# A change to a kernel

A Trainium2 kernel in raw Bass. Each change is traced through the code before it is run; then its result is given, and at the end why.

## The kernel

This version passes the check below. Parts that the changes do not touch are left out, as marked.

~~~python
import numpy as np
from contextlib import ExitStack, contextmanager
import concourse.bass as bass
from concourse import mybir
F32 = mybir.dt.float32
BF16 = mybir.dt.bfloat16
I32 = mybir.dt.int32
ALU = mybir.AluOpType
ACT = mybir.ActivationFunctionType
AX = mybir.AxisListType
P = 128
XF = 256
EF = 96
BIG = 1e30
LN_EPS = 1e-5
PAD_NODE = 1 << 20
GROUP = 28
TAPER = (14, 7, 7)
SLOTS = 4
class Shapes:
    def __init__(self, nodes, edges):
        self.N, self.E = nodes, edges
        self.NT = -(-nodes // (14 * P)) * 14
        self.NP = self.NT * P
        self.ET = -(-edges // (32 * P)) * 32
        self.EP = self.ET * P
        self.EA = -(-edges // P)
        self.EAP = self.EA * P
        body = self.EA - sum(TAPER)
        sizes = [body % GROUP] * (body % GROUP > 0) + [GROUP] * (body // GROUP) + list(TAPER)
        self.groups = []
        for n, size in enumerate(sizes):
            self.groups.append(Group(n, sum(sizes[:n]), size, sizes))
class Group:
    def __init__(self, n, first, size, sizes):
        self.n, self.first, self.size, self.end = n, first, size, first + size
        self.slot, self.use = n % SLOTS, n // SLOTS
        self.landed = 16 * sum(sizes[n % SLOTS:n + 1:SLOTS])
@contextmanager
def stage(nc, tag):
    used = []
    def sem(name):
        used.append(nc.alloc_semaphore(f"{tag}_{name}"))
        return used[-1]
    with ExitStack() as c:
        yield c, sem
    nc.clear_and_free_semaphores(used)
    nc.all_engine_barrier()
class Chain:
    def __init__(self, eng, sem):
        self.eng, self.sem, self.n = eng, sem, 0
    def __call__(self, ins):
        ins.then_inc(self.sem, 1)
        self.n += 1
        self.eng.wait_ge(self.sem, self.n)
def attention(nc, s, layer, H, keep, dr, io):
    EA = s.EA
    W = XF + 2 * H
    V = XF + H
    D = XF // H
    HP = H * P
# ... lines 62 to 68 stand in the diff
        pb = lambda n: c.enter_context(nc.psum_tensor(f"{n}{layer}", [P, 512], F32))
        rows = sb("rows_", [P, SLOTS, GROUP, W])
        ad = sb("ad_", [P, EA, H])
        own = sb("own_", [P, W])
        z = sb("z_", [P, GROUP, H])
        zm = sb("zm_", [P, GROUP, H])
        fw = sb("fw_", [P, H, GROUP])
        fa = sb("fa_", [P, H])
        fade = sb("fade_", [P, H])
        before = sb("before_", [P, V])
        diag = sb("diag_", [P, H, P])
        flows = sb("flows_", [P, H, P])
        flowsT = sb("flowsT_", [P, H, P])
        top = sb("top_", [P, H])
# ... lines 83 to 89 stand in the diff
        lower = flows[:, 0, :]
        gath_in = [sem(f"gath_in{i}") for i in range(SLOTS)]
        stored = [sem(f"stored{i}") for i in range(SLOTS)]
# ... lines 93 to 103 stand in the diff
            if layer == 1:
                sp.dma_start(nat, runs(io["dst"][0:s.EAP])).then_inc(nat_in, 16)
                sp.dma_start(nat_prev, runs(io["dst_prev"][0:s.EAP])).then_inc(nat_in, 16)
            sp.wait_ge(keep["first_out"], 16 * s.NT * layer)
# ... lines 108 to 114 stand in the diff
        def _(p):
            p.indirect_dma_start(out=own[:, :], out_offset=None, in_=table,
                                 in_offset=bass.IndirectOffsetOnAxis(ap=keep["dst0"][:, 0:1], axis=0)).then_inc(own_in, 16)
            for g in groups:
                if layer == 1 and g.n == SLOTS - 1:
# ... lines 120 to 126 stand in the diff
                        out=rows[:, g.slot, k, :], out_offset=None, in_=table,
                        in_offset=bass.IndirectOffsetOnAxis(ap=keep["src"][:, e:e + 1], axis=0),
                    ).then_inc(gath_in[g.slot], 16)
            for i in range(SLOTS):
                p.wait_ge(stored[i], 16 * len(groups[i::SLOTS]))
            p.indirect_dma_start(out=fix[:, :], out_offset=None, in_=rows_out,
                                 in_offset=bass.IndirectOffsetOnAxis(ap=keep["head"][:, 0:1], axis=0)).then_inc(fix_in, 16)
            p.wait_ge(fixed, 1)
            p.indirect_dma_start(out=rows_out, out_offset=bass.IndirectOffsetOnAxis(ap=keep["head"][:, 0:1], axis=0),
                                 in_=fix[:, :], in_offset=None).then_inc(keep["sums_out"], 16)
        @block.tensor
        def _(pe):
            if layer == 1:
                pe.wait_ge(ends_ready, 1)
                pe.matmul(pB[:, 0:P], keep["ones"][:, :], diag[:, 0, :], start=True, stop=True).then_inc(ends_spread, 1)
            pe.wait_ge(tops_ready, 1)
            pe.matmul(pB[:, 0:HP], keep["ones"][:, :], diag[:, :, :].rearrange("p h q -> p (h q)"),
                      start=True, stop=True).then_inc(tops_spread, 1)
            pe.wait_ge(flows_ready, 2)
            for h in range(H):
# ... lines 147 to 153 stand in the diff
                          skip_group_check=True)
                mm = pe.matmul(pO[:, XF + h:XF + h + 1], flowsT[:, h, :], ends[:, XF + h:XF + h + 1], start=True, stop=True,
                               skip_group_check=True)
            mm.then_inc(carried, 1)
        @block.scalar
        def _(a):
            for g in groups:
                here = rows[:, g.slot, 0:g.size, :]
                a.wait_ge(zm_ready, g.n + 1)
                a.activation(here[:, :, XF:V], zm[:, 0:g.size, :], ACT.Exp).then_inc(w_ready, 1)
                if g.n:
# ... lines 165 to 175 stand in the diff
            a.wait_ge(flows_turned, 1)
            a.activation(flowsT[:, :, :].rearrange("p h q -> p (h q)"), pT[:, 0:HP], ACT.Copy).then_inc(flows_copied, 1)
        @block.vector
        def _(v):
            link = Chain(v, vec)
            def prepare():
                chain = Chain(v, ready)
                same, off = keep["same"], keep["off"]
                v.wait_ge(nat_in, 32)
                chain(v.tensor_tensor(same[:, :], nat, nat_prev, ALU.is_equal))
                chain(v.tensor_copy(small[:, 0:1], nat[:, EA - 1:EA]))
                chain(v.tensor_scalar(diag[:, 0, :], keep["ident"][:, :], small[:, 0:1], None, ALU.mult))
                v.sem_inc(ends_ready, 1)
                chain(v.tensor_tensor_scan(lead[:, 1:EA], same[:, 1:EA], same[:, 1:EA], 1.0, ALU.mult, ALU.min))
                chain(v.tensor_reduce(small[:, 1:2], lead[:, 1:EA], AX.X, ALU.add))
                chain(v.scalar_tensor_tensor(out=keep["head"][:, :], in0=keep["pidx"][:, :], scalar=float(EA), in1=small[:, 1:2],
                                             op0=ALU.mult, op1=ALU.add))
                chain(v.memset(same[:, 0:1], 0.0))
                chain(v.tensor_scalar(off[:, 0:EA], same[:, :], -1.0, BIG, ALU.add, ALU.mult))
                chain(v.memset(off[:, EA:EA + 1], -BIG))
                chain(v.tensor_scalar(lower, keep["iota"][:, :], keep["pidx"][:, :], None, ALU.is_lt))
                chain(v.tensor_copy(small[:, 2:3], nat[:, 0:1]))
                v.wait_ge(ends_spread, 1)
                chain(v.scalar_tensor_tensor(out=keep["flow"][:, :], in0=pB[:, 0:P], scalar=small[:, 2:3], in1=lower,
                                             op0=ALU.is_equal, op1=ALU.mult))
                chain(v.tensor_scalar(keep["flow"][:, :], keep["flow"][:, :], -1.0, BIG, ALU.add, ALU.mult))
                v.sem_inc(prepared, 1)
            def destination_scores():
                v.wait_ge(first_in, 16)
                v.wait_ge(own_in, 16)
                link(v.tensor_copy(ad[:, 0, :], own[:, V:W]))
                for h in range(H):
                    link(v.tensor_tensor_scan(ad[:, :, h], keep["same"][:, :], ad[:, :, h], 0.0, ALU.mult, ALU.add))
            def maxima(g):
                here, n = rows[:, g.slot, 0:g.size, :], g.size
                prev = rows[:, groups[g.n - 1].slot, groups[g.n - 1].size - 1, :]
                v.wait_ge(gath_in[g.slot], g.landed)
                link(v.tensor_tensor(z[:, 0:n, :], here[:, :, XF:V], ad[:, g.first:g.end, :], ALU.add))
                link(v.scalar_tensor_tensor(out=z[:, 0:n, :], in0=z[:, 0:n, :], scalar=0.2, in1=z[:, 0:n, :],
                                            op0=ALU.mult, op1=ALU.max))
                for h in range(H):
                    start = prev[:, V + h:V + h + 1] if g.n else -BIG
                    link(v.tensor_tensor_scan(fw[:, h, 0:n], keep["off"][:, g.first:g.end], z[:, 0:n, h], start, ALU.add, ALU.max))
                for h in range(H):
                    link(v.tensor_tensor_scan(here[:, ::-1, V + h], keep["off"][:, g.first + 1:g.end + 1][:, ::-1],
                                              fw[:, h, 0:n][:, ::-1], -BIG, ALU.add, ALU.max))
                v.tensor_tensor(zm[:, 0:n, :], z[:, 0:n, :], here[:, :, V:W], ALU.subtract).then_inc(zm_ready, 1)
                if g.n:
                    v.scalar_tensor_tensor(out=fa[:, :], in0=prev[:, V:W], scalar=keep["off"][:, g.first:g.first + 1],
                                           in1=here[:, 0, V:W], op0=ALU.add, op1=ALU.subtract).then_inc(fa_ready, 1)
            def weigh(g):
                here = rows[:, g.slot, 0:g.size, :]
                v.wait_ge(w_ready, g.n + 1)
                for k in range(0, by_vector[g.n], 4):
# ... lines 230 to 246 stand in the diff
                    e = g.first + k
                    if k < n:
# ... lines 249 to 263 stand in the diff
            destination_scores()
            for g in groups:
                maxima(g)
                if g is last:
                    done = Chain(v, vec_t)
                    v.tensor_tensor(diag[:, :, :], keep["ident"][:, :].unsqueeze(1).to_broadcast([P, H, P]),
                                    rows[:, g.slot, g.size - 1, V:W].unsqueeze(2).to_broadcast([P, H, P]), ALU.mult).then_inc(tops_ready, 1)
                weigh(g)
                chain_rows(g)
            v.wait_ge(tops_spread, 1)
            done(v.tensor_tensor(flows[:, :, :], pB[:, 0:HP].rearrange("p (h q) -> p h q", h=H),
                                 keep["flow"][:, :].unsqueeze(1).to_broadcast([P, H, P]), ALU.add))
            done(v.tensor_reduce(top[:, :], flows[:, :, :], AX.X, ALU.max))
            v.wait_ge(fix_in, 16)
            done(v.tensor_tensor(new[:, :], fix[:, V:W], top[:, :], ALU.max))
            v.tensor_tensor(flows[:, :, :], flows[:, :, :], new[:, :].unsqueeze(2).to_broadcast([P, H, P]),
                            ALU.subtract).then_inc(exponents, 1)
            v.tensor_tensor(old[:, :], fix[:, V:W], new[:, :], ALU.subtract).then_inc(exponents, 1)
            v.wait_ge(exponents, 2)
            done(v.tensor_copy(fix[:, V:W], new[:, :]))
            v.wait_ge(flows_ready, 2)
            done(v.tensor_tensor(fix[:, 0:XF].rearrange("p (h d) -> p h d", h=H), fix[:, 0:XF].rearrange("p (h d) -> p h d", h=H),
                                 old[:, :].unsqueeze(2).to_broadcast([P, H, D]), ALU.mult))
            done(v.tensor_tensor(fix[:, XF:V], fix[:, XF:V], old[:, :], ALU.mult))
            v.wait_ge(carried, 1)
            v.tensor_tensor(fix[:, 0:V], fix[:, 0:V], pO[:, 0:V], ALU.add).then_inc(fixed, 1)
            v.wait_ge(fixed, 1)
class At:
    def __init__(self, turn, k, per=2):
        self.turn, self.k, self.per = turn, k, per
        self.n = turn * per + k
        self.par = k % 2
        self.slot = k % per
        self.half = turn + k // per
    def plus(self, d):
        return At(self.turn, self.k + d, self.per)
def steps(eng, first, loop_first, loop_end, end, step, per=2):
    for n in range(first, loop_first):
        step(At(0, n, per), n)
    turns = max(0, (loop_end - loop_first) // per)
    if turns:
        with eng.Fori(0, turns) as turn:
            for k in range(per):
                step(At(turn, loop_first + k, per), None)
    for n in range(loop_first + per * turns, end):
        step(At(0, n, per), n)
def edge_chains(nc, s, io, dr, keep):
    NT, NP, ET = s.NT, s.NP, s.ET
    JB = 14
    NBL = NT // JB
    COUNTS = 3
    EW = s.EP // P
    G = next(g for g in range(16, 0, -1) if EW % g == 0)
    GB = G // 2
    BW = EW // 2
    BLOCKS = s.EP // 2
    NS = s.NT // 2
    HID = io["w1"].shape[1]
    HC = HID // P
    GF = io["u"].shape[1]
    N2 = 2 * P
    XB = 3
    NG = EW // G
    BUFS = 3
    with stage(nc, "edge_chains") as (c, sem):
        sb = lambda n, sh, dt=F32: c.enter_context(nc.sbuf_tensor(n, sh, dt))
        last_all = sb("last_all", [P, ET])
        ea = sb("ea", [P, BUFS, G, EF])
        duo = sb("duo", [P, 2, 2, GB, EF])
        run = sb("run", [P, BUFS, GB, 2, EF])
        begin = sb("begin_e", [P, 2, EF])
        last_run = sb("last_run", [P, 2, EF])
        nat = sb("nat", [P, EW], I32)
        nat_prev = sb("nat_prev", [P, EW], I32)
        same = sb("same_e", [P, EW])
        joins = sb("joins", [P, BW])
        parts_off = sb("parts_off", [P, BW])
        cut = sb("cut_e", [P, 2])
        count_i = sb("count_i", [P, EW], I32)
        place = last_all[:, 0:EW]
# ... lines 344 to 358 left out
        carry = sb("carry_e", [P, 2, EF])
        fix = keep["als"][:, :, :].rearrange("p j h -> p (j h)")[:, 0:2 * EF].rearrange("p (m f) -> p m f", m=2)
        pU = [c.enter_context(nc.psum_tensor(f"pU{i}", [P, 512], F32)) for i in range(3)]
        pE = pU[0][0:EF, :].rearrange("p (m e) -> p m e", m=4)
        pC = pU[1][:, 0:2 * EF].rearrange("p (m f) -> p m f", m=2)
        pB = pU[2][:, 0:HC]
# ... lines 365 to 375 left out
        end = sb("end", [P, NT])
# ... lines 377 to 384 left out
        rows = sb("dst_rows", [P, 2, JB, P], I32)
# ... lines 386 to 401 left out
        pT = c.enter_context(nc.psum_tensor("pT_pre", [P, 2, N2], F32))
        pH = [c.enter_context(nc.psum_tensor(f"pH{i}", [P, 512], F32)) for i in range(4)]
# ... lines 404 to 412 left out
        nat_in, counted, masked, chained = sem("nat_in"), sem("counted"), sem("masked"), sem("chained")
# ... lines 414 to 423 left out
        block = c.enter_context(nc.Block())
        LAST = (NG - 1) % BUFS
        eav = io["ea"].rearrange("(p e) f -> p e f", p=P)
        runv = dr["rows"][0:BLOCKS, :].rearrange("(p b) f -> p b f", p=P)
# ... lines 428 to 441 left out
        def _(sp):
# ... lines 443 to 457 left out
            for q in range(2):
                sp.dma_start(dr["rows"][BLOCKS + q * P:BLOCKS + (q + 1) * P, :],
                             begin[:, :, :].rearrange("p m f -> p (m f)")).then_inc(blank_out, 16)
            for g in range(NG):
                if g == NG - 1:
                    sp.wait_ge(chained, 2 * GB * g + GB)
                    sp.dma_start(runv[:, g * GB:g * GB + GB // 2, :], run[:, g % BUFS, 0:GB // 2, :, :]
                                 .rearrange("p b m f -> p b (m f)")).then_inc(stored[g % BUFS], 16)
                    sp.wait_ge(chained, 2 * GB * (g + 1))
                    sp.dma_start(runv[:, g * GB + GB // 2:(g + 1) * GB, :], run[:, g % BUFS, GB // 2:GB, :, :]
                                 .rearrange("p b m f -> p b (m f)")).then_inc(stored[g % BUFS], 16)
                    continue
# ... lines 470 to 472 left out
                sp.wait_ge(chained, 2 * GB * (g + 1))
# ... lines 474 to 486 left out
        def _(a):
            def statistics(n):
# ... lines 489 to 492 left out
                for t in range(2):
                    a.activation(junk[:, t, :], x[:, q, t, :], ACT.Copy, accum_out=total[:, q, t:t + 1]).then_inc(totals, 1)
                a.wait_ge(totals, 4 * n + 2)
                a.activation(mean[:, q, :], total[:, q, :], ACT.Copy, scale=-1.0 / XF).then_inc(means, 1)
# ... lines 497 to 510 left out
            def turned_rows(n):
# ... lines 512 to 514 left out
                a.activation(hT[:, n % 2, :, :], pT[:, :, :], ACT.Copy).then_inc(t_copied, 1)
# ... lines 516 to 533 left out
            for i, (c0, w) in enumerate(SPREADS):
                a.wait_ge(spread, i + 1)
                a.activation(last_all[:, c0:c0 + w], pU[i % 2][:, 0:w], ACT.Copy).then_inc(spread_copied, 1)
# ... lines 537 to 558 left out
        def _(g):
# ... lines 560 to 571 left out
            for b in range(NBL):
# ... lines 573 to 575 left out
                for q in range(JB):
                    g.indirect_dma_start(
                        out=rows[:, b % 2, q, :], out_offset=None, in_=tiles_of("dst"),
# ... lines 579 to 585 left out
            g.indirect_dma_start(out=fix[:, :, :].rearrange("p m f -> p (m f)"), out_offset=None, in_=dr["rows"],
                                 in_offset=bass.IndirectOffsetOnAxis(ap=head_i[:, 0:1], axis=0)).then_inc(fix_in, 16)
            g.wait_ge(fixed, 2)
            g.indirect_dma_start(out=dr["rows"], out_offset=bass.IndirectOffsetOnAxis(ap=head_i[:, 0:1], axis=0),
                                 in_=fix[:, :, :].rearrange("p m f -> p (m f)"), in_offset=None).then_inc(keep["fix_out"], 16)
        @block.tensor
        def _(pe):
            pe.wait_ge(w_in, 16 * 4)
            for k in range(HC):
                mm = pe.matmul(pB[:, k:k + 1], w1u[:, k * P:(k + 1) * P], u0[:, :], start=True, stop=True,
# ... lines 596 to 603 left out
            def counts(n):
                if n == TURN_AT:
                    pe.wait_ge(end_ready, 1)
                    pe.transpose(pU[0][0:NT, 0:P], end[:, :], keep["ident"][:, :]).then_inc(end_turned, 1)
# ... lines 608 to 613 left out
            def turn(n):
# ... lines 615 to 617 left out
                for t in range(2):
                    for i in range(2):
                        mm = pe.transpose(pT[:, i, t * P:(t + 1) * P], hrow[:, n % 2, t, i * P:(i + 1) * P], keep["ident"][:, :])
# ... lines 621 to 646 left out
            for m in range(2):
                mm = pe.transpose(pC[:, m, :], carryT[:, m, 0:P], keep["ident"][0:EF, 0:EF])
            mm.then_inc(back, 1)
        @block.vector
        def _(v):
# ... lines 652 to 660 left out
            v.tensor_tensor(same[:, :], nat[:, :], nat_prev[:, :], ALU.is_equal).then_inc(masked, 1)
            v.memset(joins[:, 0:1], 0.0).then_inc(masked, 1)
            v.wait_ge(masked, 5)
            v.tensor_tensor(joins[:, 1:BW], same[:, 1:EW - 1:2], same[:, 2:EW:2], ALU.mult).then_inc(masked, 1)
            v.tensor_scalar(cut[:, 0:1], same[:, 0:1], -1.0, BIG, ALU.add, ALU.mult).then_inc(masked, 1)
            v.tensor_scalar(cut[:, 1:2], same[:, EW - 1:EW], -1.0, BIG, ALU.add, ALU.mult).then_inc(masked, 1)
# ... lines 667 to 682 left out
            def edges_of_tile(b):
                js = slice(b * JB, (b + 1) * JB)
                v.wait_ge(rows_in[b % 2], 16 * JB * (b // 2 + 1))
                v.tensor_tensor(le[:, :, :], rows[:, b % 2, :, :], node[:, js].unsqueeze(2).to_broadcast([P, JB, P]),
# ... lines 687 to 690 left out
            def ends():
                done(v.scalar_tensor_tensor(out=end[:, :], in0=full_i[:, :], scalar=float(P), in1=part[:, :],
                                            op0=ALU.mult, op1=ALU.add))
                v.sem_inc(end_ready, 1)
                done(v.tensor_scalar(endm[:, :], end[:, :], -1.0, 0.0, ALU.add, ALU.max))
# ... lines 696 to 709 left out
            def blocks_of_nodes():
                cnt = keep["cnt"]
                done(v.tensor_tensor(first_f[:, :], end[:, :], cnt[:, :], ALU.subtract))
                done(v.tensor_copy(keep["gather"][:, 1, :], first_f[:, :]))
                done(v.tensor_copy(half_i[:, 1, :], end[:, :]))
# ... lines 715 to 725 left out
                done(v.tensor_tensor(keep["first"][:, :], at_row[:, :], beyond[:, :], ALU.add))
# ... lines 727 to 729 left out
                done(v.scalar_tensor_tensor(out=lone[:, 1, :], in0=half[:, 1, :], scalar=-2.0, in1=end[:, :],
# ... lines 731 to 734 left out
            def heads_of_runs():
                link = Chain(v, headed)
                v.wait_ge(counted, 3)
                link(v.scalar_tensor_tensor(out=place[:, 1:EW], in0=same[:, 1:EW], scalar=float(EW), in1=count_i[:, 1:EW],
# ... lines 739 to 751 left out
                link(v.tensor_tensor(whole[:, 0:1], whole[:, 0:1], same[:, 0:1], ALU.mult))
# ... lines 753 to 773 left out
            def pairs_of_edges(g):
                v.wait_ge(ea_in[g % BUFS], 16 * (g // BUFS + 1))
                if g >= 2:
                    v.wait_ge(chained, 2 * GB * (g - 1))
                for m, op in enumerate((ALU.add, ALU.max)):
                    v.tensor_tensor(duo[:, g % 2, m, :, :], ea[:, g % BUFS, 0:G:2, :], ea[:, g % BUFS, 1:G:2, :],
                                    op).then_inc(paired, 1)
            pairs_of_edges(0)
            for e in range(BW):
# ... lines 783 to 785 left out
                if k == 0 and g == 1:
                    v.wait_ge(bias_ready, 1)
                    v.tensor_tensor(b1[:, :], b1[:, :], pB[:, :], ALU.add).then_inc(bias_added, 1)
# ... lines 789 to 796 left out
                for m, (by, op0, op1) in enumerate(((joins, ALU.mult, ALU.add), (parts_off, ALU.add, ALU.max))):
                    before = begin[:, m, :] if e == 0 else run[:, (e - 1) // GB % BUFS, (e - 1) % GB, m, :]
                    if e:
                        v.wait_ge(chained, 2 * e + m - 1)
                    v.scalar_tensor_tensor(out=run[:, g % BUFS, k, m, :], in0=before, scalar=by[:, e:e + 1],
                                           in1=duo[:, g % 2, m, k, :], op0=op0, op1=op1).then_inc(chained, 1)
# ... lines 803 to 806 left out
            v.wait_ge(chained, 2 * BW)
            v.tensor_scalar(last_run[:, 0, :], run[:, LAST, GB - 1, 0, :], same[:, EW - 1:EW], None,
# ... lines 809 to 821 left out
            v.tensor_copy(carry[:, :, :], pC[:, :, :]).then_inc(masked, 1)
            v.wait_ge(masked, 13)
            v.wait_ge(fix_in, 16)
            v.scalar_tensor_tensor(out=fix[:, 0, :], in0=carry[:, 0, :], scalar=same[:, 0:1], in1=fix[:, 0, :],
                                   op0=ALU.mult, op1=ALU.add).then_inc(fixed, 1)
            v.scalar_tensor_tensor(out=fix[:, 1, :], in0=carry[:, 1, :], scalar=cut[:, 0:1], in1=fix[:, 1, :],
# ... lines 828 to 835 left out
def node_mlp(nc, s, io, dr, keep):
    NT, NS = s.NT, s.NT // 2
    HID = io["w1"].shape[1]
    HC = HID // P
    H = 4
# ... lines 841 to 843 left out
    R = 3 * EF - 2 * P
    EA = s.EA
    BACK = 6
    with stage(nc, "node_mlp") as (c, sem):
        sb = lambda n, sh, dt=F32: c.enter_context(nc.sbuf_tensor(n, sh, dt))
        pb = lambda n: c.enter_context(nc.psum_tensor(n, [P, 512], F32))
# ... lines 850 to 883 left out
        zeros = sb("zeros", [P, EA])
        dst0 = sb("dst0", [P, 1], I32)
        pF0, pM2, pG, pGo = pb("pF0"), pb("pM2"), pb("pG_"), pb("pGo")
        pF1 = pG
        pM1 = [pb(f"pM1{i}") for i in range(4)]
# ... lines 889 to 911 left out
        block = c.enter_context(nc.Block())
# ... lines 913 to 918 left out
        def all_steps(eng, step, first=-1):
            steps(eng, first, LOOP, LOOP_END, NS + 1, step)
        @block.sync
        def _(sp):
# ... lines 923 to 926 left out
            def step(at, n):
# ... lines 928 to 936 left out
                prev = at.plus(-1)
                if n is None or n >= 1:
                    sp.wait_ge(x1b_ready, prev.n + 1)
                    sp.dma_start(tile2(x1v, prev.n), x1b[:, prev.par, :, :]).then_inc(x1_out[prev.par], 16)
                    sp.wait_ge(go_copied, prev.n * 2 + 3)
                    sp.dma_start(tile2(gv, prev.n), grow[:, prev.par, :, :]).then_inc(g_out[prev.par], 16)
# ... lines 943 to 951 left out
            for h in range(H):
                sp.dma_start(first1[:, h * EA:(h + 1) * EA], zeros[:, :]).then_inc(zeros_out, 16)
# ... lines 954 to 963 left out
        def _(g):
# ... lines 965 to 971 left out
            def last_pairs(n):
                for t in range(2):
                    g.indirect_dma_start(
                        out=agg[:, n % 2, t, :], out_offset=None, in_=dr["rows"],
                        in_offset=bass.IndirectOffsetOnAxis(ap=keep["gather"][:, 0, 2 * n + t:2 * n + t + 1], axis=0),
                    ).then_inc(agg_in[n % 2], 16)
            def scores_to_edges(n):
                for j in range(2 * n, 2 * n + 2):
                    g.wait_ge(ald_ready, j + 1)
                    g.indirect_dma_start(
                        out=dr["first1"], out_offset=bass.IndirectOffsetOnAxis(ap=keep["first"][:, j:j + 1], axis=0),
# ... lines 983 to 999 left out
        def _(pe):
# ... lines 1001 to 1008 left out
            def step(at, n):
                nxt, prev = at.plus(1), at.plus(-1)
                mlp = n is None or 0 <= n < NS
                if mlp:
                    pe.wait_ge(t_copied, at.n + 2)
                    pe.wait_ge(m1_added, at.n * KK + 2)
                    for h in range(2):
                        for kk in range(KK):
                            rows = slice(kk * R, (kk + 1) * R)
                            pe.matmul(pM1[kk][:, h * N2:(h + 1) * N2], w1r[rows, h, :], fT[rows, at.par, 2, :],
# ... lines 1019 to 1021 left out
                if n is None or n >= 1:
                    pe.wait_ge(h1_ready, prev.n * 2 + 2)
# ... lines 1024 to 1039 left out
                if n is None or n >= 1:
                    pe.wait_ge(gt_copied, prev.n + 2)
# ... lines 1042 to 1045 left out
                for t in range(2):
                    if n == 1 and t == 0:
                        pe.wait_ge(projected, 1)
                    if n is None or n >= 1:
                        pe.wait_ge(go_copied, prev.n * 2 + (t + 1))
# ... lines 1051 to 1066 left out
        def _(a):
# ... lines 1068 to 1079 left out
            def step(at, n):
                nxt, prev = at.plus(1), at.plus(-1)
                mlp = n is None or 0 <= n < NS
                if n is None or n >= 1:
                    roots(prev, 1)
# ... lines 1085 to 1088 left out
                if n is None or n >= 1:
                    normal(prev, 1, x1[:, prev.par, :, :], h1[:, :, :], h1_ready)
# ... lines 1091 to 1109 left out
        def _(v):
# ... lines 1111 to 1187 left out
            def step(at, n):
                nxt, prev = at.plus(1), at.plus(-1)
# ... lines 1190 to 1192 left out
                if back:
                    result(prev, None if n is None else n - 1)
# ... lines 1195 to 1199 left out
                if back:
                    inverse(prev, 1)
# ... lines 1202 to 1210 left out
                if back:
                    v.wait_ge(gt_ready, prev.n + 1)
# ... lines 1213 to 1220 left out
                if back:
                    for t in range(2):
                        v.wait_ge(go_ready, prev.n * 2 + (t + 1))
                        if t == 0 and (n is None or n >= 3):
                            v.wait_ge(g_out[prev.par], prev.half * 16)
                        v.tensor_copy(keep["ald"][:, bass.ds(prev.n * 2 + t, 1), :].rearrange("p o h -> p (o h)"),
                                      pGo[:, XF + H:WG]).then_inc(ald_ready, 1)
                        v.tensor_copy(keep["als"][:, bass.ds(prev.n * 2 + t, 1), :].rearrange("p o h -> p (o h)"),
                                      pGo[:, XF:XF + H])
                        if n is not None and t == 0 and prev.n == 0:
                            v.wait_ge(g1b_in, 16)
                            v.wait_ge(g1b_filled, 1)
                        v.tensor_tensor(grow[:, prev.par, t, :], pGo[:, 0:WG], g1b[:, :], ALU.add).then_inc(go_copied, 1)
                        if t == 0 and (n is None or n + 2 < NS):
                            joined_edges(at.plus(2), None if n is None else n + 2)
                if back:
                    biased(prev, None if n is None else n - 1)
# ... lines 1238 to 1259 left out
class Shares:
    def __init__(self, nc, c, sem, s, layer, H, keep, dr):
        self.s, self.H, self.keep = s, H, keep
        self.W = XF + 2 * H
        self.CH = 2 * PER
        self.rows = dr[f"sums{layer}"]
        sb = lambda n, sh: c.enter_context(nc.sbuf_tensor(f"{n}_c{layer}", sh, F32))
# ... lines 1267 to 1271 left out
        self.layer = layer
    def gather(self, g, n):
        for u in range(2):
            j = 2 * n + u
            g.indirect_dma_start(
                out=self.acc[:, n // PER % 2, j % self.CH, :], out_offset=None, in_=self.rows,
# ... lines 1278 to 1280 left out
        s, H, keep = self.s, self.H, self.keep
# ... lines 1282 to 1286 left out
        H, js = self.H, slice(ch * self.CH, (ch + 1) * self.CH)
# ... lines 1288 to 1299 left out
        H, js = self.H, slice(ch * self.CH, (ch + 1) * self.CH)
        ga, gb, den = self.shares[:, 0, js, :], self.shares[:, 1, js, :], self.den[:, :, :]
        both = self.shares[:, :, js, :].rearrange("p m j h -> p m (j h)")
# ... lines 1303 to 1307 left out
def close_first(nc, s, H, io, dr, keep):
    NT, NS = s.NT, s.NT // 2
# ... lines 1310 to 1312 left out
    BUFS = 4
    with stage(nc, "close_first") as (c, sem):
        sb = lambda n, sh, dt=F32: c.enter_context(nc.sbuf_tensor(f"{n}_c1", sh, dt))
        pb = lambda n: c.enter_context(nc.psum_tensor(f"{n}_c1", [P, 512], F32))
# ... lines 1317 to 1326 left out
        pT = [pb("pT0"), pb("pT1")]
        pO = [c.enter_context(nc.psum_tensor(f"pO{i}_c1", [P, 2, 512], F32)) for i in range(2)]
# ... lines 1329 to 1334 left out
        block = c.enter_context(nc.Block())
# ... lines 1336 to 1339 left out
        def _(sp):
            sp.dma_start(wg[:, :, :], dr["wg2"]).then_inc(w_in, 16)
            for n in range(NS + 2):
                if n < BUFS:
                    sp.dma_start(hrow[:, n, :, :], hv[n][:, :, 0:XF]).then_inc(own_in[n], 16)
                elif n < NS:
# ... lines 1346 to 1353 left out
        def _(g):
# ... lines 1355 to 1357 left out
            for n in range(NS):
# ... lines 1359 to 1362 left out
                for j in (2 * n, 2 * n + 1):
                    g.indirect_dma_start(
                        out=dr["first2"], out_offset=bass.IndirectOffsetOnAxis(ap=keep["first"][:, j:j + 1], axis=0),
                        in_=keep["ald"][:, j, 0:1], in_offset=None).then_inc(keep["first_out"], 16)
        @block.tensor
        def _(pe):
            pe.wait_ge(w_in, 16)
            for n in range(1, NS + 2):
                m = n - 1
                if m < NS:
# ... lines 1373 to 1375 left out
                    for i in range(2):
                        for u in range(2):
                            mm = pe.transpose(pT[m % 2][:, i * N2 + u * P:i * N2 + (u + 1) * P],
# ... lines 1379 to 1381 left out
                if m >= 0:
# ... lines 1383 to 1385 left out
                    for u in range(2):
                        for i in range(2):
                            mm = pe.matmul(pO[m % 2][:, u, 0:WG], h2T[:, m % 2, i, u * P:(u + 1) * P], wg[:, i, :],
# ... lines 1389 to 1391 left out
        def _(a):
            sh.exp(a, 0)
            for n in range(1, NS + 2):
                m = n - 1
                if m < NS:
# ... lines 1397 to 1401 left out
                    a.activation(below[:, m % 2, :, :], pT[m % 2][:, :].rearrange("p (i e) -> p i e", i=2), ACT.Relu,
# ... lines 1403 to 1406 left out
                if m >= 0:
# ... lines 1408 to 1410 left out
                    a.activation(two(keep["als"], m)[:, :, 0:1], pO[m % 2][:, :, XF:XF + 1], ACT.Copy)
                    a.activation(two(keep["ald"], m)[:, :, 0:1], pO[m % 2][:, :, XF + 1:XF + 2], ACT.Copy).then_inc(ald_ready, 1)
                    a.activation(grow[:, m % BUFS, :, :], pO[m % 2][:, :, 0:WG], ACT.Copy).then_inc(o_copied, 1)
        @block.vector
        def _(v):
# ... lines 1416 to 1418 left out
            for n in range(NS + 1):
# ... lines 1420 to 1438 left out
                if m >= 0:
# ... lines 1440 to 1442 left out
                    v.scalar_tensor_tensor(out=h2T[:, m % 2, :, :], in0=ex[:, m % 2, :, :], scalar=-1.0,
                                           in1=pT[m % 2][:, :].rearrange("p (i e) -> p i e", i=2),
                                           op0=ALU.add, op1=ALU.max).then_inc(h2_ready, 1)
def close_last(nc, s, H, io, dr, keep):
    NT, NS = s.NT, s.NT // 2
    BUFS = 6
    with stage(nc, "close_last") as (c, sem):
        sb = lambda n, sh, dt=F32: c.enter_context(nc.sbuf_tensor(f"{n}_c2", sh, dt))
# ... lines 1451 to 1458 left out
        block = c.enter_context(nc.Block())
# ... lines 1460 to 1508 left out
def setup(nc, s, keep):
    with stage(nc, "setup") as (c, sem):
        diag = c.enter_context(nc.sbuf_tensor("diag", [P, P], I32))
        cols = c.enter_context(nc.sbuf_tensor("cols", [P, P], I32))
        filled = sem("filled")
        block = c.enter_context(nc.Block())
# ... lines 1515 to 1526 left out
def gnn_layer_then_gat(nc, s, io):
    H1, H2 = io["g1_src"].shape[0], io["g2_src"].shape[0]
    dram = lambda n, sh, dt=F32: nc.dram_tensor(n, sh, dt).ap()
    dr = dict(rows=dram("rows_d", [s.EP // 2 + 2 * P, 2 * EF]), pre=dram("pre_d", [s.NT // 2, P, io["w1"].shape[1] // P, 2 * P]),
              x1=dram("x1_d", [s.NP, XF]), wg2=dram("wg2_d", [P, 2, XF + 2]))
    for layer, H in ((1, H1), (2, H2)):
        dr[f"table{layer}"] = dram(f"table{layer}_d", [s.NP, XF + 2 * H])
        dr[f"sums{layer}"] = dram(f"sums{layer}_d", [s.EAP, XF + 2 * H])
        dr[f"first{layer}"] = dram(f"first{layer}_d", [s.EAP + s.NP, H])
    with ExitStack() as c:
        sb = lambda n, sh, dt=F32: c.enter_context(nc.sbuf_tensor(n, sh, dt))
        keep = dict(ident=sb("k_ident", [P, P]), iota=sb("k_iota", [P, P], BF16), ones=sb("k_ones", [P, P]),
                    cnt=sb("k_cnt", [P, s.NT]), pidx=sb("k_pidx", [P, 1]),
                    als=sb("k_als", [P, s.NT, H1]), ald=sb("k_ald", [P, s.NT, H1]),
                    gather=sb("k_gather", [P, 3, s.NT], I32), first=sb("k_first", [P, s.NT], I32),
                    src=sb("k_src", [P, s.EA], I32), dst0=sb("k_dst0", [P, 1], I32), head=sb("k_head", [P, 1], I32),
                    same=sb("k_same", [P, s.EA]), off=sb("k_off", [P, s.EA + 1]), flow=sb("k_flow", [P, P]))
        for name in ("fix_out", "first_out", "sums_out"):
            keep[name] = c.enter_context(nc.semaphore(name))
        setup(nc, s, keep)
        with ExitStack() as c2:
            keep["lone"] = c2.enter_context(nc.sbuf_tensor("k_lone", [P, 4, s.NT], F32))
# ... lines 1549 to 1580 left out
~~~

## The check

Each version is built for the chip and then run in the instruction-level simulator with its race detector on. The run must end, and the outputs must be finite and agree with the reference within bounds. A version can fail by a data race, a semaphore race, a deadlock, NaN or inf, wrong values, a read of memory that it has not written, or a refusal by the build. The simulator fills memory that was never written with NaN and refuses most reads of bytes that still belong to an earlier tile.

## Change 1, to the kernel above

~~~diff
--- before.py
+++ after.py
@@ -62,7 +62,9 @@
     groups = s.groups
     last = groups[-1]
     table, rows_out, first = dr[f"table{layer}"], dr[f"sums{layer}"], dr[f"first{layer}"]
-    by_vector = [0 if H == 1 else 4 * max(1, round(0.43 * g.size / 4)) for g in groups]
+    by_vector = [0 if H == 1 else min(g.size // 4 * 4, 4 * max(1, round(0.72 * g.size / 4))) for g in groups]
+    duos = [-(-g.size // 2) for g in groups]
+    first_duo = [sum(duos[:g.n]) for g in groups]
     by_scalar = [g.size - n for g, n in zip(groups, by_vector)]
     with stage(nc, f"attention{layer}") as (c, sem):
         sb = lambda n, sh, dt=F32: c.enter_context(nc.sbuf_tensor(f"{n}{layer}", sh, dt))
@@ -83,7 +85,9 @@
         new = sb("new_", [P, H])
         old = sb("old_", [P, H])
         fix = sb("fix_", [P, W])
-        pB, pT, pO = pb("pB_"), pb("pT_"), pb("pO_")
+        pB, pT = pb("pB_"), pb("pT_")
+        pO = pB
+        pC = c.enter_context(nc.psum_tensor(f"pC_{layer}", [P, 6, 512], F32))
         spare = rows[:, SLOTS - 1, :, :].rearrange("p k w -> p (k w)")
         nat, nat_prev = spare[:, 0:EA].bitcast(I32), spare[:, EA:2 * EA].bitcast(I32)
         lead, small = spare[:, 2 * EA:3 * EA], spare[:, 3 * EA:3 * EA + 4]
@@ -93,11 +97,13 @@
         own_in, first_in, nat_in = sem("own_in"), sem("first_in"), sem("nat_in")
         ready, ends_ready, ends_spread, prepared = sem("ready"), sem("ends_ready"), sem("ends_spread"), sem("prepared")
         vec, zm_ready, fa_ready, w_ready, fade_ready = sem("vec_"), sem("zm_ready"), sem("fa_ready"), sem("w_ready"), sem("fade_ready")
-        weighed_dve, weighed_act, chained = sem("weighed_dve"), sem("weighed_act"), sem("chained")
+        weighed_dve, weighed_act, chained, copied = sem("weighed_dve"), sem("weighed_act"), sem("chained"), sem("copied")
         tops_ready, tops_spread, fix_in, exponents, flows_ready = (sem(n) for n in ("tops_ready", "tops_spread", "fix_in", "exponents", "flows_ready"))
         flows_turned, flows_copied, carried, vec_t, fixed = (sem(n) for n in ("flows_turned", "flows_copied", "carried", "vec_t", "fixed"))
         block = c.enter_context(nc.Block())
         runs = lambda view: view.rearrange("(p e) -> p e", p=P)
+        def running(g, k):
+            return pC[:, (first_duo[g.n] + k // 2) % 3 * 2 + k % 2, 0:V]
         outv = rows_out.rearrange("(p e) f -> p (e f)", p=P)
         @block.sync
         def _(sp):
@@ -108,7 +114,7 @@
             sp.dma_start(ad[:, :, :].rearrange("p e h -> p (e h)"),
                          first[0:s.EAP, :].rearrange("(p e) h -> p (e h)", p=P)).then_inc(first_in, 16)
             for g in groups:
-                sp.wait_ge(chained, g.end - 1)
+                sp.wait_ge(copied, first_duo[g.n] + duos[g.n])
                 sp.dma_start(outv[:, g.first * W:g.end * W],
                              rows[:, g.slot, 0:g.size, :].rearrange("p k w -> p (k w)")).then_inc(stored[g.slot], 16)
         @block.gpsimd
@@ -120,7 +126,8 @@
                     p.wait_ge(prepared, 1)
                 if g.use:
                     p.wait_ge(stored[g.slot], 16 * g.use)
-                    p.wait_ge(chained, groups[g.n - SLOTS].end)
+                    p.wait_ge(zm_ready, g.n - SLOTS + 2)
+                    p.wait_ge(fa_ready, g.n - SLOTS + 1)
                 for k in range(g.size):
                     e = g.first + k
                     p.indirect_dma_start(
@@ -147,7 +154,7 @@
                 mm = pe.transpose(pT[:, h * P:(h + 1) * P], flows[:, h, :], keep["ident"][:, :])
             mm.then_inc(flows_turned, 1)
             pe.wait_ge(flows_copied, 1)
-            pe.wait_ge(chained, EA - 1)
+            pe.wait_ge(copied, sum(duos))
             ends = rows[:, last.slot, last.size - 1, :]
             for h in range(H):
                 pe.matmul(pO[:, h * D:(h + 1) * D], flowsT[:, h, :], ends[:, h * D:(h + 1) * D], start=True, stop=True,
@@ -165,11 +172,24 @@
                     a.wait_ge(fa_ready, g.n)
                     a.activation(fade[:, :], fa[:, :], ACT.Exp).then_inc(fade_ready, 1)
                 a.wait_ge(w_ready, g.n + 1)
-                for k in range(by_vector[g.n], g.size):
+                def weigh(k):
                     for h in range(H):
                         part = here[:, k, h * D:(h + 1) * D]
                         ins = a.activation(part, part, ACT.Copy, scale=here[:, k, XF + h:XF + h + 1])
                     ins.then_inc(weighed_act, 1)
+                left = list(range(by_vector[g.n], g.size))
+                ahead = 4 if H == 1 else 0
+                for k in left[:ahead]:
+                    weigh(k)
+                left = left[ahead:]
+                for d in range(duos[g.n]):
+                    n = min(2, g.size - 2 * d)
+                    a.wait_ge(chained, min(g.first + 2 * d + 3, g.end))
+                    bank = (first_duo[g.n] + d) % 3 * 2
+                    a.activation(here[:, 2 * d:2 * d + n, 0:V], pC[:, bank:bank + n, 0:V], ACT.Copy).then_inc(copied, 1)
+                    for k in left[:2]:
+                        weigh(k)
+                    left = left[2:]
             a.wait_ge(exponents, 2)
             a.activation(flows[:, :, :], flows[:, :, :], ACT.Exp).then_inc(flows_ready, 1)
             a.activation(old[:, :], old[:, :], ACT.Exp).then_inc(flows_ready, 1)
@@ -230,17 +250,17 @@
                     part = here[:, k:k + 4, 0:XF].rearrange("p k (h d) -> p k h d", h=H)
                     by = here[:, k:k + 4, XF:V].unsqueeze(3).to_broadcast([P, 4, H, D])
                     v.tensor_tensor(part, part, by, ALU.mult).then_inc(weighed_dve, 1)
-            def carry(g, prev, to):
+            def carry(g, prev, row, to):
                 v.wait_ge(fade_ready, g.n)
                 if H == 1:
-                    v.scalar_tensor_tensor(out=to, in0=prev, scalar=fade[:, 0:1], in1=to, op0=ALU.mult,
+                    v.scalar_tensor_tensor(out=to, in0=prev, scalar=fade[:, 0:1], in1=row, op0=ALU.mult,
                                            op1=ALU.add).then_inc(chained, 1)
                     return
                 v.tensor_tensor(before[:, 0:XF].rearrange("p (h d) -> p h d", h=H), prev[:, 0:XF].rearrange("p (h d) -> p h d", h=H),
                                 fade[:, :].unsqueeze(2).to_broadcast([P, H, D]), ALU.mult).then_inc(vec, 1)
                 link.n += 1
                 link(v.tensor_tensor(before[:, XF:V], prev[:, XF:V], fade[:, :], ALU.mult))
-                v.tensor_tensor(to, to, before[:, :], ALU.add).then_inc(chained, 1)
+                v.tensor_tensor(to, row, before[:, :], ALU.add).then_inc(chained, 1)
             def chain_rows(g):
                 here, n = rows[:, g.slot, 0:g.size, :], by_vector[g.n]
                 for k in range(g.size):
@@ -249,15 +269,21 @@
                         v.wait_ge(weighed_dve, sum(by_vector[:g.n]) // 4 + (k // 4 + 1))
                     else:
                         v.wait_ge(weighed_act, sum(by_scalar[:g.n]) + (k - n + 1))
+                    if e:
+                        v.wait_ge(chained, e)
+                    duo = first_duo[g.n] + k // 2
+                    if k == 0 and g.n:
+                        v.wait_ge(copied, duo)
+                    elif k % 2 == 0 and duo >= 3:
+                        v.wait_ge(copied, duo - 2)
+                    row, to = here[:, k, 0:V], running(g, k)
                     if e == 0:
-                        continue
-                    if e > 1:
-                        v.wait_ge(chained, e - 1)
-                    to = here[:, k, 0:V]
-                    if k == 0:
-                        carry(g, rows[:, groups[g.n - 1].slot, groups[g.n - 1].size - 1, 0:V], to)
+                        v.tensor_copy(to, row).then_inc(chained, 1)
+                    elif k == 0:
+                        before_it = groups[g.n - 1]
+                        carry(g, running(before_it, before_it.size - 1), row, to)
                     else:
-                        v.scalar_tensor_tensor(out=to, in0=here[:, k - 1, 0:V], scalar=keep["same"][:, e:e + 1], in1=to,
+                        v.scalar_tensor_tensor(out=to, in0=running(g, k - 1), scalar=keep["same"][:, e:e + 1], in1=row,
                                                op0=ALU.mult, op1=ALU.add).then_inc(chained, 1)
             if layer == 1:
                 prepare()
~~~

### Trace

**Step 1. The hunks in order.**
- Hunk 1: `by_vector` gets factor 0.72 and a `min` with `g.size // 4 * 4`. `duos` and `first_duo` are new lists, counted in row pairs.
- Hunk 2: `pO` becomes an alias of `pB`. A new PSUM tensor `pC` is `[P, 6, 512]` F32.
- Hunk 3: a semaphore `copied`, and `running(g, k)`, which gives bank `duo % 3 * 2 + k % 2` of `pC`, columns 0:V.
- Hunk 4: the store of a group waits `copied` instead of `chained`.
- Hunk 5: a slot's new gather waits `zm_ready` and `fa_ready` instead of `chained`.
- Hunk 6: the tensor queue's final matmuls wait `copied`.
- Hunk 7: the scalar queue interleaves `weigh` with copies of `pC` back into `rows`.
- Hunks 8 and 9: `carry` takes a separate `row`. The chain runs in `pC`, and `chained` now also counts row 0.

**Step 2. Does PSUM hold it, and are the operands legal?** `pB` and `pT` take one 2 KiB bank each and `pC` six, so 8 banks, exactly the 16 KiB per partition. `keep` holds only SBUF tensors and semaphores. V is 260 at H=4 and 257 at H=1, so each running row stays in one bank. The Trainium skill's PSUM page says a VectorE instruction may take only one tensor input from PSUM. `in0=running(g, k - 1)` is PSUM and `in1=row` is SBUF, while `carry` pairs `prev` in PSUM with `fade` or `before` in SBUF. Outputs are F32, a 4-byte dtype. The scalar copy reads `pC[:, bank:bank+n, 0:V]`, two banks in one F32 instruction, which the skill allows. All legal.

**Step 3. Does the alias `pO = pB` overwrite a live value?** The tops matmul fills 512 columns of `pB`, and the vector reads them into `flows` through `done(...)`, which waits for completion. After that come `exponents`, the scalar's Exp, `flows_ready`, `pe.wait_ge(flows_ready, 2)`, the transposes, and only then the `pO` matmuls. Each of those has `start=True`, so old tops data is overwritten rather than added to. `v.wait_ge(carried, 1)` guards the final read. The layer 1 `ends_spread` use ends before `tops_ready`, since `prepare` is chained. No overlap.

**Step 4. The count in `chained`.** Row 0 does `v.tensor_copy(to, row).then_inc(chained, 1)`, so after row e the value is e+1. Row e first does `v.wait_ge(chained, e)`: row 1 waits 1, row 28 waits 28. In `carry` at H=4 the two `before` products raise `vec`, `link.n` is advanced by one by hand, and `link` waits for both before the add. Each row gives one increment. Consistent.

**Step 5. Can scalar and vector meet in one bank?** Copy d waits `min(g.first + 2 * d + 3, g.end)`. With first=0 and d=0 that is 3: rows 0, 1 and 2 are finished, and row 2 was the last reader of duo 0's bank 1. The copy reads banks 0 and 1 while row 3 reads bank 2 and writes bank 3. Row 6 starts duo 3, which returns to bank 0; it waits `copied >= 1`, so duo 0 has been copied. Row 8 waits 2. Row 7 writes bank 1, behind row 6's wait.

At a group's end, copy 13 of size 28 waits 28 only, so row 28 has not yet read the last bank. Does row 28's read then collide with this copy? Row 28 has k=0 and `v.wait_ge(copied, duo)` with duo=14, so the copy has finished. A size 7 group has 4 duos, the last with n=1; `running(before_it, 6)` gives bank half 0 of that duo, the one the copy read. No pair of engines shares a bank.

**Step 6. Does the scalar/vector loop stop for ever?** H=4, size 28: `round(5.04)` is 5, so 20 vector rows and 8 scalar rows. Copies 0 to 3 need `chained` 3 to 9, all vector-weighed rows, and after them rows 20 to 27 are weighed. Size 14: 12 and 2, weighed after copy 0. Size 7: 4 and 3. Copy 0 needs 3, then rows 4 and 5 are weighed; copy 1 needs 5, so row 4, ready; then row 6; copies 2 and 3 need 7, ready.

H=1: four rows ahead, and copy d needs 2d+3 rows with 4+2d weighed. Size 7's last copy needs 7 with 10 permitted. The vector's need, `copied >= duo - 2`, concerns copies whose `chained` values are already met.

A first group of size 1 to 3 at H=4 would have `by_vector` 0 and `ahead` 0: copy 0 would wait for rows that the scalar weighs only after it, a deadlock. Does that size occur? It depends on the edge count, which is not printed. The old formula gave 4 for such a group, with a `by` slice `k:k + 4` that runs past the group's rows and a negative `by_scalar`. The passing version is therefore unlikely to have met it. Size 4 gives 4 and 0. Sizes 5 and 6 leave 1 and 2 rows, weighed after copy 0, which needs only 3 rows.

**Step 7. Order across groups.** Scalar reaches group g's Exp after group g-1's copies, which need `chained` at that group's end; vector has finished those rows before it waits `w_ready` for g. `fade` is rewritten only after those copies, hence after `carry(g-1)`. No cycle, no overwrite.

**Step 8. Does a copy destroy something still needed?** Copy d writes columns 0:V of rows 2d and 2d+1. Their weights in XF:V were used by `weigh` before the chain consumed them: row k waits `weighed_dve` or `weighed_act`, and the copy waits `chained`. The vector's `weigh` of later rows touches other rows. The copied XF:V holds the running denominators, as the in-place version stored. `prev[:, V:W]` in the next `maxima` is outside 0:V.

**Step 9. Gather into a reused slot.** For n=4 the wait is `stored[0] >= 16`, `zm_ready >= 2`, `fa_ready >= 1`. Group 0's late readers are group 1's scans and its `fa`. The scans are linked before the second `zm` increment, and `fa` for group 1 is the first `fa_ready`. The carry now reads `pC`, not `rows`. The store waits `copied >= duos[0]`, which follows every chain read, and the V:W writes are linked before those. The gather needs group n-3's `zm`, whose own gather comes earlier in the queue. Ordered.

**Step 10. The tail.** `pe.wait_ge(copied, sum(duos))` means the last row's 0:V is in `rows`. `flows_copied` comes from the same scalar queue after all copies. `copied` is raised only by ScalarE, which the skill calls strict FIFO, so every threshold names definite copies. The stage allocates and clears it.

**Step 11. Weighing.** The one possible fault is the tiny first group at H=4, whose size is not printed and which the earlier formula could hardly carry. The riskiest new access is row 28's read of the previous group's last bank, closed by `v.wait_ge(copied, duo)`. The forecast is a pass.

Verdict before the run: it passes the check (chance of passing: 89 in 100).

### Result

The version passed the check. It also gave the right result on a Trainium2 chip.

## Why change 1 passed

A near version failed with a data race:

~~~text
PsumBankConflict: PSUM bank conflict (core 0): Activation READ(pC_1) and the earlier DVE READ(pC_1) both use PSUM bank 4, partitions 0-31, and nothing orders them: the earlier instruction is DVE instruction #4215 and engine Activation is only synchronized with DVE instructions through #4214.
[cut]
~~~

From that version to this one:

~~~diff
--- before.py
+++ after.py
@@ -86,6 +86,7 @@
         old = sb("old_", [P, H])
         fix = sb("fix_", [P, W])
-        pB, pT, pO = pb("pB_"), pb("pT_"), pb("pO_")
-        pC = c.enter_context(nc.psum_tensor(f"pC_{layer}", [P, 4, 512], F32))
+        pB, pT = pb("pB_"), pb("pT_")
+        pO = pB
+        pC = c.enter_context(nc.psum_tensor(f"pC_{layer}", [P, 6, 512], F32))
         spare = rows[:, SLOTS - 1, :, :].rearrange("p k w -> p (k w)")
         nat, nat_prev = spare[:, 0:EA].bitcast(I32), spare[:, EA:2 * EA].bitcast(I32)
@@ -103,5 +104,5 @@
         runs = lambda view: view.rearrange("(p e) -> p e", p=P)
         def running(g, k):
-            return pC[:, (first_duo[g.n] + k // 2) % 2 * 2 + k % 2, 0:V]
+            return pC[:, (first_duo[g.n] + k // 2) % 3 * 2 + k % 2, 0:V]
         outv = rows_out.rearrange("(p e) f -> p (e f)", p=P)
         @block.sync
@@ -184,6 +185,6 @@
                 for d in range(duos[g.n]):
                     n = min(2, g.size - 2 * d)
-                    a.wait_ge(chained, g.first + 2 * d + n)
-                    bank = (first_duo[g.n] + d) % 2 * 2
+                    a.wait_ge(chained, min(g.first + 2 * d + 3, g.end))
+                    bank = (first_duo[g.n] + d) % 3 * 2
                     a.activation(here[:, 2 * d:2 * d + n, 0:V], pC[:, bank:bank + n, 0:V], ACT.Copy).then_inc(copied, 1)
                     for k in left[:2]:
@@ -272,6 +273,8 @@
                         v.wait_ge(chained, e)
                     duo = first_duo[g.n] + k // 2
-                    if k % 2 == 0 and duo >= 2:
-                        v.wait_ge(copied, duo - 1)
+                    if k == 0 and g.n:
+                        v.wait_ge(copied, duo)
+                    elif k % 2 == 0 and duo >= 3:
+                        v.wait_ge(copied, duo - 2)
                     row, to = here[:, k, 0:V], running(g, k)
                     if e == 0:
~~~

The riskiest place is the scalar copy of `pC` while the vector chain still needs the same bank: row 2 reads row 1's result from the second bank of duo 0. The line `a.wait_ge(chained, min(g.first + 2 * d + 3, g.end))` makes copy 0 wait for `chained` 3, so row 2, the last reader, is done. At a group's end the `min` cuts that short: copy 13 of a 28-row first group waits 28 only. There `if k == 0 and g.n: v.wait_ge(copied, duo)` holds row 28 until all 14 copies are done.

The near version waited `g.first + 2 * d + n`, which is 2 for copy 0. Row 2's read of `pC` was then unordered with the scalar read. The message fits: an Activation READ and a DVE READ of `pC_1` in one bank, with Activation synchronized only through #4214 while #4215 reads. The message does not name rows; likely #4215 is the row right after a copied pair.

The rule comes from the PSUM skill page, and the message agrees: two engines on one bank and quadrant collide, reads against reads included. The version also ran right on the chip; the near version there is not run.

The trace in hindsight. Step 5 decided it: it names row 2 as the last reader of duo 0's second bank and closes the group end with `v.wait_ge(copied, duo)`, the two places the near version lacked. Recounted, its values hold: 3 for copy 0, `copied` 1 at row 6, 2 at row 8, 28 for copy 13, and duo 14 at row 28.

Step 3 is false where it says "fills 512 columns of `pB`" without condition: `pB[:, 0:HP]` is 512 columns at H=4 but 128 at H=1. The closing of the alias does not depend on it.

Step 2 is false where it says that `carry` pairs `prev` with `before`: `prev` meets `fade` at H=4 and `fade` and `row` at H=1, while `before` is the output of those products and is then added to `row`, both in SBUF. Its finding of one PSUM input per instruction stands.

Step 6 rests on an edge count that is not printed. The pass settles that no H=4 first group of 1 to 3 rows stopped this run; such a size is not run.

To carry over, when a running result moves into PSUM and another engine copies it out, check that the copy waits for the next row's read as well as the write, or that this read waits for the copy, as here at the group boundary, since two reads in one bank and quadrant also collide.
